# Two-level Strassen-Winograd graph kernel: issue order of the first block sums, residual buffers of the layer-0 projections, and placement of the row-to-hidden transposes

A Trainium2 kernel in Tile, reviewed for correctness before it was run.

## The reference

~~~python
import numpy as np
import jax
import jax.numpy as jnp
def _softmax(x, axis=-1):
    return jax.nn.softmax(x, axis=axis)
def _gelu(x):
    return jax.nn.gelu(x, approximate=True)
def _silu(x):
    return jax.nn.silu(x)
def _sigmoid(x):
    return jax.nn.sigmoid(x)
def _layernorm(x, axis=-1, eps=1e-5):
    m = jnp.mean(x, axis=axis, keepdims=True)
    v = jnp.var(x, axis=axis, keepdims=True)
    return (x - m) / jnp.sqrt(v + eps)
def _scatter_add(tgt, idx, src, axis=0):
    return tgt.at[idx].add(src)
def _segment_sum(src, seg, n):
    return jax.ops.segment_sum(src, seg, n)
kernel_name = 'mk_adj_resnorm_d2_adj_128_c4e846'
def setup_inputs(seed: int = 0):
    np.random.seed(seed)
    _w = jnp.asarray
    def _rec_inputs():
        import jax
        import jax.numpy as jnp
        _gk = jax.random.key(seed)
        x = -0.0003929 + 0.9999 * jax.random.normal(jax.random.fold_in(_gk, 1), (16, 1024, 128), jnp.float32)
        _a = jax.random.bernoulli(jax.random.fold_in(_gk, 2), 0.015625, (1024, 1024))
        _a = jnp.logical_or(_a, jnp.swapaxes(_a, -1, -2))
        _a = jnp.logical_or(_a, jnp.eye(1024, dtype=bool))
        _af = _a.astype(jnp.float32)
        _af = _af * jax.random.uniform(jax.random.fold_in(_gk, 3), (1024, 1024), jnp.float32, 0.05, 0.00012207)
        adj = _af
        return x, adj
    x, adj = _rec_inputs()
    def _L0_gnn_setup():
        import jax, jax.numpy as jnp
        import numpy as np
        key = jax.random.key(seed)
        k1, k2, k3, k4 = jax.random.split(key, 4)
        B, N, F_in, F_out = (16, 8192, 128, 128)
        x = jax.random.normal(k1, (B, N, F_in), dtype=jnp.float32)
        adj = jax.random.uniform(k2, (N, N), dtype=jnp.float32) / N
        stdv = 1.0 / np.sqrt(F_in)
        weight = jax.random.uniform(k3, (F_in, F_out), dtype=jnp.float32, minval=-stdv, maxval=stdv)
        bias = jax.random.uniform(k4, (F_out,), dtype=jnp.float32, minval=-stdv, maxval=stdv)
        return {'x': x, 'adj': adj, 'weight': weight, 'bias': bias}
    _L0_gnn_all = _L0_gnn_setup()
    _L0_gnn_in = {k: v for k, v in _L0_gnn_all.items() if k in ('weight', 'bias', )}
    del _L0_gnn_all
    def _L1_gnn_setup():
        import jax, jax.numpy as jnp
        import numpy as np
        B, N, D = (32, 1024, 128)
        TIME_STEP = 5
        key = jax.random.key(seed)
        ks = jax.random.split(key, 12)
        s2 = 1.0 / np.sqrt(2 * D)
        s1 = 1.0 / np.sqrt(D)
        return {'input': jax.random.normal(ks[0], (B, N, D), jnp.float32), 'in_matrix': jax.random.uniform(ks[1], (N, N), jnp.float32), 'out_matrix': jax.random.uniform(ks[2], (N, N), jnp.float32), 'w3_w': jax.random.normal(ks[3], (D, 2 * D), jnp.float32) * s2, 'w3_b': jnp.zeros((D,), jnp.float32), 'u3_w': jax.random.normal(ks[4], (D, D), jnp.float32) * s1, 'u3_b': jnp.zeros((D,), jnp.float32), 'w4_w': jax.random.normal(ks[5], (D, 2 * D), jnp.float32) * s2, 'w4_b': jnp.zeros((D,), jnp.float32), 'w5_w': jax.random.normal(ks[6], (D, 2 * D), jnp.float32) * s2, 'w5_b': jnp.zeros((D,), jnp.float32), 'u5_w': jax.random.normal(ks[7], (D, D), jnp.float32) * s1, 'u5_b': jnp.zeros((D,), jnp.float32), 'time_step': TIME_STEP}
    _L1_gnn_all = _L1_gnn_setup()
    _L1_gnn_in = {k: v for k, v in _L1_gnn_all.items() if k in ('w3_w', 'w3_b', 'u3_w', 'u3_b', 'w4_w', 'w4_b', 'w5_w', 'w5_b', 'u5_w', 'u5_b', )}
    del _L1_gnn_all
    return {
        "x": x,
        "adj": adj,
        "L0_gnn_weight": _L0_gnn_in["weight"],
        "L0_gnn_bias": _L0_gnn_in["bias"],
        "L1_gnn_w3_w": _L1_gnn_in["w3_w"],
        "L1_gnn_w3_b": _L1_gnn_in["w3_b"],
        "L1_gnn_u3_w": _L1_gnn_in["u3_w"],
        "L1_gnn_u3_b": _L1_gnn_in["u3_b"],
        "L1_gnn_w4_w": _L1_gnn_in["w4_w"],
        "L1_gnn_w4_b": _L1_gnn_in["w4_b"],
        "L1_gnn_w5_w": _L1_gnn_in["w5_w"],
        "L1_gnn_w5_b": _L1_gnn_in["w5_b"],
        "L1_gnn_u5_w": _L1_gnn_in["u5_w"],
        "L1_gnn_u5_b": _L1_gnn_in["u5_b"],
    }
def reference(x, adj, L0_gnn_weight, L0_gnn_bias, L1_gnn_w3_w, L1_gnn_w3_b, L1_gnn_u3_w, L1_gnn_u3_b, L1_gnn_w4_w, L1_gnn_w4_b, L1_gnn_w5_w, L1_gnn_w5_b, L1_gnn_u5_w, L1_gnn_u5_b):
    import jax
    import jax.numpy as jnp
    def _L0_gnn_ref(x, adj, weight, bias):
        import jax, jax.numpy as jnp
        import numpy as np
        support = jnp.einsum('bnf,fo->bno', x, weight)
        output = jnp.einsum('nm,bmo->bno', adj, support)
        return output + bias
    def _L1_gnn_ref(input, in_matrix, out_matrix, w3_w, w3_b, u3_w, u3_b, w4_w, w4_b, w5_w, w5_b, u5_w, u5_b, time_step):
        import jax, jax.numpy as jnp
        import numpy as np
        B, N, D = (32, 1024, 128)
        TIME_STEP = 5
        def step(h, _):
            m_in = jnp.einsum('nm,bmd->bnd', in_matrix, h)
            m_out = jnp.einsum('nm,bmd->bnd', out_matrix, h)
            av = jnp.concatenate([m_in, m_out], axis=-1)
            u3 = h @ u3_w.T + u3_b
            z = jax.nn.sigmoid(av @ w3_w.T + w3_b + u3)
            r = jax.nn.sigmoid(av @ w4_w.T + w4_b + u3)
            hv = jnp.tanh(av @ w5_w.T + w5_b + (r * h @ u5_w.T + u5_b))
            h = (1.0 - z) * h + z * hv
            return (h, None)
        h, _ = jax.lax.scan(step, input, None, length=time_step)
        return h
    x = _layernorm(x + _L0_gnn_ref(x, adj, L0_gnn_weight, L0_gnn_bias), axis=-1)
    x = _layernorm(x + _L1_gnn_ref(x, adj, adj, L1_gnn_w3_w, L1_gnn_w3_b, L1_gnn_u3_w, L1_gnn_u3_b, L1_gnn_w4_w, L1_gnn_w4_b, L1_gnn_w5_w, L1_gnn_w5_b, L1_gnn_u5_w, L1_gnn_u5_b, 5), axis=-1)
    return x
~~~

## The kernel before

This version deadlocked:

~~~text
DeadlockException: Deadlock detected!
Tile pa_67_x0_335 (needed by I-345, InstMatmult from kernel.py::257) is waiting for a slot of tag 'a' of pool 'ps_m' (bufs=1); all of that tag's slots are held by pa_3_x0_308.
If the tiles on a line above must be live at the same time, raise bufs= for their tag or give some of them another tag.
  line 499, in kernel: with _tile.TileContext(nc) as tc:
~~~

~~~python
from collections import deque
from contextlib import ExitStack
import concourse.bass as bass
import concourse.tile as tile
from concourse import mybir
from concourse.bass import ts
from concourse.masks import make_identity
from concourse._compat import with_exitstack
F32 = mybir.dt.float32
AF = mybir.ActivationFunctionType
ALU = mybir.AluOpType
EPS = 1e-5
STEPS = 5
QUAD = 4
@with_exitstack
def kernel_body(
    ctx: ExitStack,
    tc: tile.TileContext,
    x: bass.AP,
    adj: bass.AP,
    w0: bass.AP,
    b0: bass.AP,
    w3_w: bass.AP,
    w3_b: bass.AP,
    u3_w: bass.AP,
    u3_b: bass.AP,
    w4_w: bass.AP,
    w4_b: bass.AP,
    w5_w: bass.AP,
    w5_b: bass.AP,
    u5_w: bass.AP,
    u5_b: bass.AP,
    out: bass.AP,
):
    nc = tc.nc
    B, N, D = x.shape
    P = 128
    C = N // P
    HALF = N // 2
    QT = N // 4
    CH = C // 2
    assert D == P and N == 1024 and B % QUAD == 0
    NQ = B // QUAD
    PSUM = bass.MemoryType.PSUM
    const = ctx.enter_context(tc.tile_pool(name="const", bufs=1))
    work = ctx.enter_context(tc.tile_pool(name="work", bufs=1))
    dram = ctx.enter_context(tc.tile_pool(name="dram", bufs=1, space=bass.MemoryType.DRAM))
    ps_m = ctx.enter_context(tc.tile_pool(name="ps_m", bufs=1, space=PSUM))
    ps_g = ctx.enter_context(tc.tile_pool(name="ps_g", bufs=3, space=PSUM))
    rows = const.tile([P, QUAD, C, D], F32, name="rows")
    hid = const.tile([P, QUAD, N], F32, name="hid")
    agg = const.tile([P, QUAD, N], F32, name="agg")
    tsum = const.tile([P, 4, 2, CH, D], F32, name="tsum")
    first = const.tile([P, 2, N], F32, name="first")
    hvs = const.tile([P, 2, HALF], F32, name="hvs")
    inner = [const.tile([P, 4, 2, 2, D], F32, name=f"inner{i}") for i in range(2)]
    ypad = [const.tile([P, C, D], F32, name=f"ypad{i}") for i in range(2)]
    z_of = [tsum[:, i].rearrange("p k c d -> p (k c d)") for i in (1, 0)]
    rh_of = [tsum[:, i].rearrange("p k c d -> p (k c d)") for i in (2, 3)]
    hid_rows = hid.rearrange("p b (c d) -> p b c d", c=C)
    saved = dram.tile([B, P, N], F32, name="saved")
    seeded = [ps_m.tile([P, HALF], F32, name=f"seeded{i}") for i in range(2)]
    pb = ps_m.tile([P, HALF], F32, name="pb")
    def bank(name):
        return ps_g.tile([P, HALF], F32, tag="g", name=name)
    def as_rows(b, src):
        return src[b].rearrange("(p c) d -> p c d", c=C)
    def load(q, dst, src_of, ks=range(QUAD)):
        for k in ks:
            nc.sync.dma_start(dst[:, k], src_of(q * QUAD + k))
    def x_rows(b):
        return as_rows(b, x)
    def saved_rows(b):
        return saved[b].rearrange("p (c d) -> p c d", c=C)
    queues = (nc.sync, nc.scalar)
    adj_rows = adj.rearrange("(p c) m -> c p m", c=C)
    raws = [agg[:, c] if c < CH else hid[:, c - CH] for c in range(C)]
    for h in range(2):
        for c in range(h * CH, h * CH + CH):
            queues[c % 2].dma_start(raws[c], adj_rows[c])
        for k in (2 * h, 2 * h + 1):
            queues[k % 2].dma_start(rows[:, k], x_rows(k))
    ident = const.tile([P, P], F32, name="ident")
    make_identity(nc, ident)
    blk = [const.tile([P, 2, CH, HALF], F32, name=f"a{i}") for i in range(2)]
    s1 = const.tile([P, CH, HALF], F32, name="s1")
    s2 = const.tile([P, CH, HALF], F32, name="s2")
    s4 = const.tile([P, CH, HALF], F32, name="s4")
    outer = {
        1: blk[0][:, 0], 2: blk[0][:, 1], 3: s4, 4: blk[1][:, 1], 5: s1, 6: s2, 7: blk[1][:, 0],
    }
    e12 = const.tile([P, 2, 4, 2, QT], F32, name="e12")
    extra = {n: const.tile([P, 3, 2, QT], F32, name=f"e{n}") for n in range(3, 8)}
    extra.update({1: e12[:, 0], 2: e12[:, 1]})
    def quarter(n, i, j):
        return outer[n][:, 2 * j : 2 * j + 2, ts(i, QT)]
    left = {}
    for n in outer:
        e = extra[n]
        left[n] = {
            1: quarter(n, 0, 0), 2: quarter(n, 0, 1), 3: e[:, 2], 4: quarter(n, 1, 1),
            5: e[:, 0], 6: e[:, 1], 7: e[:, 3] if n < 3 else quarter(n, 1, 0),
        }
    def left_sums(a11, a12, a21, a22, s1, s2, s3, s4):
        nc.vector.tensor_add(s1, a21, a22)
        nc.vector.tensor_sub(s2, s1, a11)
        nc.vector.tensor_sub(s4, a12, s2)
        nc.vector.tensor_sub(s3, a11, a21)
    def inner_left(n):
        lt = left[n]
        left_sums(lt[1], lt[2], quarter(n, 1, 0), lt[4], lt[5], lt[6], lt[7], lt[3])
    def inner_left_12():
        a = [[blk[0][:, :, 2 * j : 2 * j + 2, ts(i, QT)] for j in range(2)] for i in range(2)]
        left_sums(*a[0], *a[1], e12[:, :, 0], e12[:, :, 1], e12[:, :, 3], e12[:, :, 2])
    def turn_adj(c):
        cols = raws[c].rearrange("p (q k) -> p k q", k=C)
        i, at = divmod(c, CH)
        for j in range(2):
            pt = bank(f"pt_adj_{c}_{j}")
            pt3 = pt.rearrange("p (k q) -> p k q", k=CH)
            for k in range(CH):
                nc.tensor.transpose(pt3[:, k, :], cols[:, j * CH + k, :], ident)
            dst = blk[i][:, j, :, ts(at, P)]
            if j == 0 and i == 0:
                nc.vector.tensor_copy(dst, pt3)
            else:
                nc.scalar.copy(dst, pt3)
    for t in (pb, *seeded):
        for k in range(CH):
            nc.tensor.matmul(t[:, ts(k, P)], ident, ident, start=(k == 0), stop=True,
                             skip_group_check=True)
    for c in range(CH):
        turn_adj(c)
    inner_left_12()
    w0_sb = const.tile([P, D], F32, name="w0_sb")
    b0_bc = const.tile([P, D], F32, name="b0_bc")
    bias = const.tile([P, 8], F32, name="bias")
    bz = const.tile([P, 1], F32, name="bz")
    br = const.tile([P, 1], F32, name="br")
    bh = const.tile([P, 1], F32, name="bh")
    power = const.tile([P, C], F32, name="power")
    nc.vector.memset(power, -0.5)
    w_t = {n: const.tile([P, D], F32, name=f"{n}_t") for n in ("w3", "w4", "w5", "u3", "u5")}
    def layer0_weights():
        nc.sync.dma_start(w0_sb, w0)
        nc.sync.dma_start(b0_bc, bass.AP(tensor=b0.tensor, offset=b0.offset, ap=[[0, P], [1, D]]))
    raw_of = {
        "w3": (w3_w, hvs[:, 0, : 2 * D]), "w4": (w4_w, hvs[:, 0, 2 * D :]),
        "w5": (w5_w, hvs[:, 1, : 2 * D]), "u3": (u3_w, hvs[:, 1, 2 * D : 3 * D]),
        "u5": (u5_w, hvs[:, 1, 3 * D :]),
    }
    def load_layer1_weights():
        for j, v in enumerate((w3_b, w4_b, w5_b, u3_b, u5_b)):
            nc.sync.dma_start(bias[:, j : j + 1], v[:, None])
        for w, raw in raw_of.values():
            nc.sync.dma_start(raw, w)
    def layer1_weights():
        tc.keep_in_program_order(nc.vector.tensor_add(bz, bias[:, 0:1], bias[:, 3:4]))
        nc.vector.tensor_add(br, bias[:, 1:2], bias[:, 3:4])
        nc.vector.tensor_add(bh, bias[:, 2:3], bias[:, 4:5])
        for name, (w, raw) in raw_of.items():
            if w.shape[1] == 2 * D:
                tc.keep_in_program_order(
                    nc.vector.tensor_add(raw[:, :D], raw[:, :D], raw[:, D : 2 * D])
                )
            pt = bank(f"pt_{name}")
            tc.keep_in_program_order(nc.tensor.transpose(pt[:, :P], raw[:, :D], ident))
            nc.vector.tensor_copy(w_t[name], pt[:, :P])
    def layernorm(y, tag, store, now=False):
        n = y.shape[1]
        stats = work.tile([P, n, 6], F32, tag=f"stats{n}", bufs=2, name=f"stats_{tag}")
        mv = work.tile([P, n, 2], F32, tag=f"mv{n}", bufs=2, name=f"mv_{tag}")
        for c in range(n):
            nc.vector.bn_stats(stats[:, c, :], y[:, c, :])
            nc.vector.bn_aggr(mv[:, c, :], stats[:, c, :])
        rstd = work.tile([P, n], F32, tag=f"rstd{n}", bufs=6, name=f"rstd_{tag}")
        shift = work.tile([P, n], F32, tag=f"shift{n}", bufs=6, name=f"shift_{tag}")
        nc.gpsimd.tensor_scalar(rstd, mv[:, :, 1], EPS, None, ALU.add)
        nc.gpsimd.tensor_tensor(rstd, rstd, power[:, :n], ALU.pow)
        nc.gpsimd.tensor_tensor(shift, mv[:, :, 0], rstd, ALU.mult)
        nc.gpsimd.tensor_scalar(shift, shift, -1.0, None, ALU.mult)
        def apply(c):
            return nc.scalar.activation(
                y[:, c, :], y[:, c, :], AF.Identity,
                bias=shift[:, c : c + 1], scale=rstd[:, c : c + 1],
            )
        def put():
            nc.sync.dma_start(store, y)
        if now:
            for c in range(n):
                apply(c)
            put()
        else:
            for c in range(n):
                waiting.append((slot[0], lambda c=c: tc.keep_in_program_order(apply(c))))
            waiting.append((slot[0], put))
    waiting = deque()
    slot = [0]
    def drain(n, age=3):
        slot[0] += 1
        while waiting and n > 0 and slot[0] - waiting[0][0] >= age:
            waiting.popleft()[1]()
            n -= 1
    def inner_sums(xs, dst):
        ins = nc.vector.tensor_sub(dst[0], xs(0, 1), xs(0, 0))
        nc.vector.tensor_sub(dst[1], xs(1, 1), dst[0])
        nc.vector.tensor_sub(dst[2], xs(1, 1), xs(0, 1))
        nc.vector.tensor_sub(dst[3], xs(1, 0), dst[1])
        return ins
    def blocks_of(src, ns):
        halves = src.rearrange("p b (h j c) d -> p b h j c d", h=2, j=2)
        if ns == (1, 2):
            return lambda j, k: halves[:, k, :, j]
        if ns == (3,):
            return lambda j, k: halves[:, 2 + k, 1:2, j]
        at = {(6, 7): slice(1, 3), (5, 4): slice(0, 4, 3)}[ns]
        return lambda j, k: tsum[:, at, k, 2 * j : 2 * j + 2]
    def sums_of(src, ns):
        t = inner[0 if ns in ((1, 2), (6, 7)) else 1]
        return inner_sums(blocks_of(src, ns), [t[:, i, : len(ns)] for i in range(4)])
    def outer_sums(src, early=True, late=True):
        lo, hi = src[:, 0:2], src[:, 2:4]
        if early:
            nc.vector.tensor_sub(tsum[:, 2], hi[:, :, CH:], hi[:, :, :CH])
            nc.vector.tensor_add(tsum[:, 1], tsum[:, 2], lo[:, :, :CH])
        if late:
            nc.vector.tensor_sub(tsum[:, 0], hi[:, :, :CH], lo[:, :, :CH])
            nc.vector.tensor_sub(tsum[:, 3], lo[:, :, CH:], tsum[:, 1])
    def chain(tag, src, ns, results, hooks, order=(1, 5, 6, 2, 7, 3, 4)):
        xs = blocks_of(src, ns)
        t = inner[0 if ns in ((1, 2), (6, 7)) else 1]
        w = len(ns) * QT
        right = {
            1: xs(0, 0), 2: xs(1, 0), 3: xs(1, 1), 4: t[:, 3], 5: t[:, 0], 6: t[:, 1], 7: t[:, 2],
        }
        def flat(t):
            return t[:, :w].rearrange("p (o q) -> p o q", o=len(ns))
        pa = ps_m.tile([P, HALF], F32, tag="a", name=f"pa_{tag}")
        pc = ps_m.tile([P, HALF], F32, tag="c", name=f"pc_{tag}")
        fa, fb, fc = flat(pa), flat(pb), flat(pc)
        x11, x12, x21, x22 = results(0, 0), results(0, 1), results(1, 0), results(1, 1)
        after = {
            1: lambda: nc.scalar.copy(fb, fa),
            5: lambda: nc.scalar.copy(x22, fc),
            6: lambda: nc.scalar.copy(x12, fb),
            2: lambda: nc.scalar.copy(x11, fa),
            7: lambda: nc.vector.tensor_add(x22, fb, x22),
            3: lambda: nc.vector.tensor_add(x12, fc, x12),
            4: lambda: nc.scalar.copy(x21, fb),
        }
        bank_of = {1: pa, 2: pa, 5: pc, 3: pc, 6: pb, 7: pb, 4: pb}
        for a in order:
            for hook in hooks.get(a, ()):
                hook()
            for o, n in enumerate(ns):
                for c in range(2):
                    nc.tensor.matmul(
                        bank_of[a][:, ts(o, QT)], right[a][:, o, c, :], left[n][a][:, c, :],
                        start=(a in (1, 5) and o == 0 and c == 0), stop=(c == 1),
                        skip_group_check=True,
                    )
            with tc.high_priority():
                after[a]()
            drain(3 if len(ns) == 2 else 1)
        for hook in hooks.get("end", ()):
            hook()
    def aggregate(tag, src, hooks):
        c12 = agg[:, 2:4, :HALF]
        room = src.rearrange("p b c d -> p b (c d)")
        def two(t):
            return t.rearrange("p (k n) -> p k n", k=2)
        def into(t):
            v = t.rearrange("p o (k i n) -> p o k i n", k=2, i=2)
            return lambda i, k: v[:, :, k, i]
        chain(f"12_{tag}", src, (1, 2), into(first), hooks.get(12, {}))
        sums_of(src, (6, 7))
        nc.vector.tensor_add(agg[:, 0:2, :HALF], two(first[:, 0]), two(first[:, 1]))
        chain(
            f"3_{tag}", src, (3,), lambda i, k: agg[:, 2 + k : 3 + k, ts(i, QT)], hooks.get(3, {}),
        )
        sums_of(src, (5, 4))
        p6, p7, p5, p4 = (room[:, k] for k in range(4))
        chain(f"67_{tag}", src, (6, 7), into(room[:, 0:2]), hooks.get(67, {}))
        nc.vector.tensor_add(p6, p6, first[:, 0])
        nc.vector.tensor_add(p7, p7, p6)
        nc.vector.tensor_add(c12, c12, two(p6))
        chain(
            f"54_{tag}", src, (5, 4), into(room[:, 2:4]), hooks.get(54, {}),
            order=(1, 5, 6, 2, 7, 4, 3),
        )
        for dst, a, b in ((0, p7, p4), (1, p7, p4), (2, p7, p5), (3, p7, p5)):
            cols = ts(dst % 2, HALF)
            nc.vector.tensor_add(agg[:, dst, HALF:], a[:, cols], b[:, cols])
            if dst >= 2:
                nc.vector.tensor_add(agg[:, dst, :HALF], agg[:, dst, :HALF], p5[:, cols])
    def project(q, k, y):
        b = q * QUAD + k
        for h in range(2):
            po = seeded[h]
            po3 = po.rearrange("p (k d) -> p k d", k=CH)
            with tc.high_priority():
                nc.scalar.copy(po3, b0_bc[:, None, :].broadcast_to([P, CH, D]))
            for c in range(CH):
                nc.tensor.matmul(
                    po3[:, c, :], agg[:, k, ts(h * CH + c, P)], w0_sb, start=False, stop=True,
                    skip_group_check=True,
                )
            with tc.high_priority():
                nc.vector.tensor_add(y[:, ts(h, CH), :], po3, y[:, ts(h, CH), :])
        layernorm(y, f"0_{b}", saved_rows(b))
    def gate_half(tag, k, h):
        z, rh = z_of[k % 2], rh_of[k % 2]
        cols = ts(h, HALF)
        pu = bank(f"pu_{tag}_{k}_{h}")
        pz = seeded[h]
        nc.tensor.matmul(
            pu, w_t["u3"], hid[:, k, cols], start=True, stop=True, skip_group_check=True
        )
        nc.scalar.copy(pz, pu)
        nc.tensor.matmul(
            pu, w_t["w4"], agg[:, k, cols], start=False, stop=True, skip_group_check=True
        )
        nc.scalar.activation(rh[:, cols], pu, AF.Sigmoid, bias=br)
        nc.vector.tensor_mul(rh[:, cols], rh[:, cols], hid[:, k, cols])
        nc.tensor.matmul(
            pz, w_t["w3"], agg[:, k, cols], start=False, stop=True, skip_group_check=True
        )
        nc.scalar.activation(z[:, cols], pz, AF.Sigmoid, bias=bz)
    def gates(tag, k):
        for h in range(2):
            gate_half(tag, k, h)
    def update(tag, k):
        z, rh = z_of[k % 2], rh_of[k % 2]
        for h in range(2):
            cols = ts(h, HALF)
            ph = bank(f"ph_{tag}_{k}_{h}")
            nc.tensor.matmul(ph, w_t["w5"], agg[:, k, cols], start=True, stop=False)
            nc.tensor.matmul(ph, w_t["u5"], rh[:, cols], start=False, stop=True)
            hv = hvs[:, h]
            nc.scalar.activation(hv, ph, AF.Tanh, bias=bh)
            nc.vector.tensor_sub(hv, hv, hid[:, k, cols])
            nc.vector.tensor_mul(hv, hv, z[:, cols])
            nc.vector.tensor_add(hid[:, k, cols], hid[:, k, cols], hv)
    def turn(name, src):
        pt = bank(name)
        pt3 = pt.rearrange("p (k q) -> p k q", k=CH)
        for c in range(CH):
            nc.tensor.transpose(pt3[:, c, :], src(c), ident)
        return pt3
    def back_to_rows(tag, k):
        for h in range(2):
            pt = turn(f"pt_{tag}_{k}_{h}", lambda c: hid[:, k, ts(h * CH + c, P)])
            nc.scalar.copy(rows[:, k, ts(h, CH), :], pt)
    def to_hidden(q, k):
        for h in range(2):
            pt = turn(f"pt0_{q}_{k}_{h}", lambda c: rows[:, k, h * CH + c, :])
            nc.scalar.copy(hid[:, k, ts(h, HALF)], pt.rearrange("p k q -> p (k q)"))
    def finish(q, k, y, now=False, parts=1):
        b = q * QUAD + k
        dst = as_rows(b, out)
        for h in range(2):
            cols = ts(h, CH)
            pt = turn(f"pt1_{b}_{h}", lambda c: hid[:, k, ts(h * CH + c, P)])
            with tc.high_priority():
                nc.vector.tensor_add(y[:, cols, :], pt, y[:, cols, :])
            if parts == 2:
                layernorm(y[:, cols, :], f"1_{b}_{h}", dst[:, cols, :], now)
        if parts == 1:
            layernorm(y, f"1_{b}", dst, now)
    def call(f, *args):
        return lambda: f(*args)
    def projections(q):
        room = rooms[q % 2]
        ys = [ypad[0], ypad[1], room[:, 0], room[:, 1]]
        for k in (2, 3):
            nc.sync.dma_start(ys[k], x_rows(q * QUAD + k))
        return {a: [call(project, q, k, ys[k])] for k, a in enumerate((5, 2, 3, "end"))}
    rooms = [rows, hid_rows]
    def turn_rest():
        for c in range(CH, C):
            turn_adj(c)
    def outer_left():
        left_sums(outer[1], outer[2], outer[7], outer[4], s1, s2, outer[7], s4)
        inner_left(3)
    for q in range(NQ):
        room = rooms[q % 2]
        hooks = {}
        if q == 0:
            hooks[12] = {
                5: [turn_rest],
                6: [outer_left, call(sums_of, rows, (3,))],
                7: [call(outer_sums, rows), call(inner_left, 6), call(inner_left, 7)],
            }
            hooks[67] = {1: [call(inner_left, 5), call(inner_left, 4)]}
            layer0_weights()
            tc.keep_in_program_order(sums_of(rows, (1, 2)))
        else:
            hooks[12] = projections(q - 1)
            hooks[12][6] = [call(sums_of, room, (3,)), call(outer_sums, room, False, True)]
        def fetch(q=q):
            drain(99, 0)
            for k in range(2):
                nc.sync.dma_start(ypad[k], x_rows(q * QUAD + k))
            if q + 1 < NQ:
                load(q + 1, rooms[(q + 1) % 2], x_rows)
            else:
                load(0, rows, saved_rows)
            if q == 0:
                load_layer1_weights()
        def ahead(room):
            sums_of(room, (1, 2))
            outer_sums(room, True, False)
        hooks.setdefault(67, {})["end"] = [fetch]
        hooks[54] = {7: [call(ahead, rooms[(q + 1) % 2])]}
        if q == 1:
            hooks[54][4] = [layer1_weights]
        aggregate(f"x{q}", room, hooks)
    y_of = [ypad[0], ypad[1], hvs.rearrange("p h (c d) -> p (h c) d", c=CH), ypad[0]]
    def finish_early(q, k):
        nc.sync.dma_start(y_of[k], saved_rows(q * QUAD + k))
        finish(q, k, y_of[k])
    for q in range(NQ):
        for s in range(STEPS):
            tag = f"{q}_{s}"
            if s == 0:
                hooks = {54: {}}
                if q == 0:
                    hooks[12] = projections(NQ - 1)
                    hooks[12][6] = [call(sums_of, rows, (3,)), call(outer_sums, rows, False, True)]
                else:
                    load(q, rows, saved_rows)
                    sums_of(rows, (1, 2))
                    sums_of(rows, (3,))
                    outer_sums(rows)
                    hooks[12] = {
                        a: [call(finish_early, q - 1, k)] for k, a in ((1, 5), (2, 2), (3, "end"))
                    }
                hooks[3] = {6: [call(to_hidden, q, 0)], 7: [call(to_hidden, q, 1)]}
                hooks[67] = {6: [call(to_hidden, q, 2)], 7: [call(to_hidden, q, 3)]}
                hooks[67]["end"] = [call(drain, 99, 0)]
            else:
                def rest(tag=tag):
                    back_to_rows(tag, 3)
                    sums_of(rows, (3,))
                    outer_sums(rows)
                hooks = {12: {6: [call(back_to_rows, tag, 2)], 7: [rest]}, 54: {}}
            hooks[54][4] = [call(gate_half, tag, 0, 0)]
            aggregate(tag, rows, hooks)
            at = f"{q}_{s + 1}"
            last = s == STEPS - 1
            end = last and q == NQ - 1
            if end:
                load(q, rows, saved_rows)
            gate_half(tag, 0, 1)
            gates(tag, 1)
            update(tag, 0)
            gates(tag, 2)
            update(tag, 1)
            if end:
                finish(q, 0, rows[:, 0], True)
            elif last:
                finish_early(q, 0)
            else:
                back_to_rows(at, 0)
            gates(tag, 3)
            update(tag, 2)
            if not last:
                back_to_rows(at, 1)
                sums_of(rows, (1, 2))
            if end:
                with tc.high_priority():
                    update(tag, 3)
                for k in (1, 2):
                    finish(q, k, rows[:, k], True)
                finish(q, 3, rows[:, 3], True, 2)
            else:
                update(tag, 3)
_INS = [
    "x", "adj", "L0_gnn_weight", "L0_gnn_bias",
    "L1_gnn_w3_w", "L1_gnn_w3_b", "L1_gnn_u3_w", "L1_gnn_u3_b", "L1_gnn_w4_w", "L1_gnn_w4_b",
    "L1_gnn_w5_w", "L1_gnn_w5_b", "L1_gnn_u5_w", "L1_gnn_u5_b",
]
_OUTS = [((16, 1024, 128), "float32")]
def kernel(**inputs):
    import numpy as _np
    import concourse.bacc as _bacc
    import concourse.tile as _tile
    from concourse import mybir as _mybir
    from concourse.bass_utils import run_bass_kernel_spmd as _run
    nc = _bacc.Bacc("TRN2", target_bir_lowering=False, num_devices=1)
    arrays, args = {}, []
    for name in _INS:
        a = _np.ascontiguousarray(inputs[name])
        arrays[f"in_{name}_dram"] = a
        args.append(nc.dram_tensor(f"in_{name}_dram", a.shape, _mybir.dt.from_np(a.dtype), kind="ExternalInput").ap())
    for i, (shape, dtype) in enumerate(_OUTS):
        dt = _mybir.dt.from_np(_np.dtype(dtype))
        args.append(nc.dram_tensor(f"out_{i}_dram", shape, dt, kind="ExternalOutput").ap())
    with _tile.TileContext(nc) as tc:
        kernel_body(tc, *args)
    r = _run(nc, [arrays], core_ids=[0])
    got = tuple(r.results[0][f"out_{i}_dram"] for i in range(len(_OUTS)))
    return got[0]
~~~

## The change

The kernel multiplies the adjacency by four batches at a time with a two-level Winograd scheme. It interleaves the previous quad's projection, layernorm and transposes as hooks between matmul groups. This revision queues the first `sums_of(rows, (1, 2))` behind the last vector instruction of `inner_left_12` through `tc.issue_after`, instead of pinning one returned instruction. It also moves the residual rows of batches 2 and 3 into `room[:, 2]` and `room[:, 3]`, and runs `to_hidden` for those batches late in the 67 chain, once their deferred layernorms have been issued.

~~~diff
--- before.py
+++ after.py
@@ -104,15 +104,15 @@
     def left_sums(a11, a12, a21, a22, s1, s2, s3, s4):
         nc.vector.tensor_add(s1, a21, a22)
         nc.vector.tensor_sub(s2, s1, a11)
         nc.vector.tensor_sub(s4, a12, s2)
-        nc.vector.tensor_sub(s3, a11, a21)
+        return nc.vector.tensor_sub(s3, a11, a21)
     def inner_left(n):
         lt = left[n]
         left_sums(lt[1], lt[2], quarter(n, 1, 0), lt[4], lt[5], lt[6], lt[7], lt[3])
     def inner_left_12():
         a = [[blk[0][:, :, 2 * j : 2 * j + 2, ts(i, QT)] for j in range(2)] for i in range(2)]
-        left_sums(*a[0], *a[1], e12[:, :, 0], e12[:, :, 1], e12[:, :, 3], e12[:, :, 2])
+        return left_sums(*a[0], *a[1], e12[:, :, 0], e12[:, :, 1], e12[:, :, 3], e12[:, :, 2])
     def turn_adj(c):
         cols = raws[c].rearrange("p (q k) -> p k q", k=C)
         i, at = divmod(c, CH)
         for j in range(2):
@@ -130,9 +130,9 @@
             nc.tensor.matmul(t[:, ts(k, P)], ident, ident, start=(k == 0), stop=True,
                              skip_group_check=True)
     for c in range(CH):
         turn_adj(c)
-    inner_left_12()
+    last_left = inner_left_12()
     w0_sb = const.tile([P, D], F32, name="w0_sb")
     b0_bc = const.tile([P, D], F32, name="b0_bc")
     bias = const.tile([P, 8], F32, name="bias")
     bz = const.tile([P, 1], F32, name="bz")
@@ -201,13 +201,12 @@
         while waiting and n > 0 and slot[0] - waiting[0][0] >= age:
             waiting.popleft()[1]()
             n -= 1
     def inner_sums(xs, dst):
-        ins = nc.vector.tensor_sub(dst[0], xs(0, 1), xs(0, 0))
+        nc.vector.tensor_sub(dst[0], xs(0, 1), xs(0, 0))
         nc.vector.tensor_sub(dst[1], xs(1, 1), dst[0])
         nc.vector.tensor_sub(dst[2], xs(1, 1), xs(0, 1))
         nc.vector.tensor_sub(dst[3], xs(1, 0), dst[1])
-        return ins
     def blocks_of(src, ns):
         halves = src.rearrange("p b (h j c) d -> p b h j c d", h=2, j=2)
         if ns == (1, 2):
             return lambda j, k: halves[:, k, :, j]
@@ -216,9 +215,9 @@
         at = {(6, 7): slice(1, 3), (5, 4): slice(0, 4, 3)}[ns]
         return lambda j, k: tsum[:, at, k, 2 * j : 2 * j + 2]
     def sums_of(src, ns):
         t = inner[0 if ns in ((1, 2), (6, 7)) else 1]
-        return inner_sums(blocks_of(src, ns), [t[:, i, : len(ns)] for i in range(4)])
+        inner_sums(blocks_of(src, ns), [t[:, i, : len(ns)] for i in range(4)])
     def outer_sums(src, early=True, late=True):
         lo, hi = src[:, 0:2], src[:, 2:4]
         if early:
             nc.vector.tensor_sub(tsum[:, 2], hi[:, :, CH:], hi[:, :, :CH])
@@ -370,9 +369,9 @@
     def call(f, *args):
         return lambda: f(*args)
     def projections(q):
         room = rooms[q % 2]
-        ys = [ypad[0], ypad[1], room[:, 0], room[:, 1]]
+        ys = [ypad[0], ypad[1], room[:, 2], room[:, 3]]
         for k in (2, 3):
             nc.sync.dma_start(ys[k], x_rows(q * QUAD + k))
         return {a: [call(project, q, k, ys[k])] for k, a in enumerate((5, 2, 3, "end"))}
     rooms = [rows, hid_rows]
@@ -392,9 +391,10 @@
                 7: [call(outer_sums, rows), call(inner_left, 6), call(inner_left, 7)],
             }
             hooks[67] = {1: [call(inner_left, 5), call(inner_left, 4)]}
             layer0_weights()
-            tc.keep_in_program_order(sums_of(rows, (1, 2)))
+            with tc.issue_after(last_left.ins):
+                sums_of(rows, (1, 2))
         else:
             hooks[12] = projections(q - 1)
             hooks[12][6] = [call(sums_of, room, (3,)), call(outer_sums, room, False, True)]
         def fetch(q=q):
@@ -435,10 +435,11 @@
                     hooks[12] = {
                         a: [call(finish_early, q - 1, k)] for k, a in ((1, 5), (2, 2), (3, "end"))
                     }
                 hooks[3] = {6: [call(to_hidden, q, 0)], 7: [call(to_hidden, q, 1)]}
-                hooks[67] = {6: [call(to_hidden, q, 2)], 7: [call(to_hidden, q, 3)]}
-                hooks[67]["end"] = [call(drain, 99, 0)]
+                hooks[67] = {
+                    4: [call(to_hidden, q, 2)], "end": [call(drain, 99, 0), call(to_hidden, q, 3)],
+                }
             else:
                 def rest(tag=tag):
                     back_to_rows(tag, 3)
                     sums_of(rows, (3,))
~~~

## The check

The check is the build for the chip, then a run in the instruction-level simulator with its race detector on. The run must end, and the outputs must be finite and agree with the reference within bounds. The ways it can end:

A. it passes
B. a data race: two accesses to the same memory (SBUF, PSUM or DRAM) that nothing orders, a PSUM bank conflict among them
C. a semaphore race: a wait that different increments can meet, or an increment or clear that is not ordered with a wait and can change what the wait sees
D. deadlock or hang: instructions wait on each other for ever, whether the build finds the cycle, the simulator stops, or the run times out
E. NaN or inf turns up in an output or on the way
F. wrong values: finite, but they differ from the reference by more than the check allows
G. a read of memory that was never written or still holds another tile's data, or an access out of bounds
H. the build refuses the kernel: no space, an operand or instruction that the hardware rules do not allow, or a check of the builder such as low-precision accumulation
I. the chip stops the program with an error

## The review, before the run

**Slots and the earlier deadlock.** The old code called `keep_in_program_order` on the first of four subtractions after all four had been traced. The fourth reads `dst[1]`, which reads `dst[0]`. An edge from the newest vector instruction back to the first would therefore be a cycle.

The message fits that reading. Without `inner[0]`, steps 5, 6, 7, 3 and 4 of chain 12 stop, while steps 1 and 2 free `pa_12`. `pa_3` is then written, but its `fb` copy waits for `pb`, so `pa_67` starves.

Now `issue_after(last_left.ins)` points all four subtractions at an instruction traced before them. The remaining pins wrap a single, just-traced instruction.

All other lifetimes nest in program order:
- `pa` and `pc` live inside one chain, and no hook opens another chain.
- Each `g` bank is evacuated within its helper.
- At most four deferred layernorms are outstanding against six `rstd` and `shift` slots.

**Deferred layernorms against `hid`.** This is the place that deserves the least trust. In step `0_0`, `projections(3)` uses `hid_rows[:, 2]` and `hid_rows[:, 3]` as `y`, and `to_hidden` later overwrites them. Each layernorm queues 9 items with age 3.
- Chain 12 pushes k0 at slot 1, k1 at 3, k2 at 5 and k3 at 7. It pops 3 at each of its last four steps, which finishes k0 and three items of k1.
- Chain 3 pops one per step, which finishes k1 and one item of k2.
- Chain 67 pops 3 per step. After a=6, k2 is complete, including its `put`.
- `to_hidden(q, 2)` runs before a=4, the last step, so it is safe. `to_hidden(q, 3)` runs after `drain(99, 0)` in the same `"end"` list.

`to_hidden` for 0 and 1 touches `hid[:, 0:2]`, which no longer holds a residual. All four read `rows` before they are overwritten. Chain 67 writes only `room[:, 0:2]`, after chain 3, and chain 54 writes `room[:, 2:4]`.

**Residual loads.** The loads into `room[:, 2]` and `room[:, 3]` are traced after the final additions that read `p5` and `p4`. `fetch` drains everything before it refills that room.

In layer 1, `ypad[0]` is reused for k=3 at chain 12 `"end"`. The k=0 items leave at the third, fourth and fifth steps. `hvs` is drained at 67 `"end"`, before the next `update`.

**PSUM bits.** The Trainium skill's page "PSUM — Partial Sum Buffer" says a ScalarE write leaves the written bits alone and that a starting matmul clears its whole bank. `pb` and `seeded` get their bits from the identity matmuls and never see `start=True` again, so seeded accumulation adds. In `pa` and `pc`, only the first matmul starts; the second column group finds clear bits and overwrites. Same-bank accesses to one tensor stay serialized. There are exactly eight banks: two `seeded`, `pb`, `a`, `c`, three `g`.

**Algebra.** `inner_sums` yields T1, T2, T3 and -T4, so adding step 4 gives U3 - M4. The outer `tsum` order matches `slice(1, 3)` and `slice(0, 4, 3)`. In-place S3 is written last in `left_sums`. `tsum` entries reused for `z` and `rh` in the 54 hook are 1 and 2, while the chain reads 0 and 3. Summing the two halves of `w3`, `w4` and `w5` is valid because both adjacency arguments are equal.

**Space.** SBUF comes to about 212,640 bytes per partition with 32-byte rounding. The skill's page "SBUF — State Buffer" gives about 208 KiB usable, 212,992 bytes. That fits by a few hundred bytes, and the change adds no tile.

**Rest.** Every read region is written first. Vector instructions take at most one PSUM input, and operands start at partition 0. fp32 with two Winograd levels should stay within ordinary bounds. Data and DMA ordering is generated from tile accesses, and the deferred work is traced before each overwrite. The remaining doubt is whether `.ins` is the form `issue_after` expects, and the thin SBUF margin.

A 0.81, B 0.02, C 0.01, D 0.06, E 0.01, F 0.03, G 0.02, H 0.04, I 0.00

Forecast: A

## The result

The version passed the check.

## Why

**Issue order of the first sums.** In code order, `pa_3_x0` is created by the chain for product 3, and `pa_67_x0` by the following chain. In the deadlocked version the holder is `pa_3_x0` and the later `pa_67_x0` waits for its slot.

The old line was `tc.keep_in_program_order(sums_of(rows, (1, 2)))`. Here `sums_of` returned the first of four subtractions, so the pin came after all four were traced. The fourth reads `dst[1]`, which reads `dst[0]`. If the pin adds an edge from the newest earlier vector instruction, that edge closes a cycle through the first, second and fourth, and their parts of `inner[0]` are never produced.

Steps 5, 6 and 4 of chain 12 read those parts, and step 7 follows step 6 in `pb`. Steps 1 and 2 read nothing from `inner[0]`, so `pa_12` is released and `pa_3` is written. Its copy `nc.scalar.copy(fb, fa)` then waits for `pb`, which still has chain 12 readers to come. This accounts for the message.

The new line, `with tc.issue_after(last_left.ins):`, ties all four subtractions to an instruction traced before them, so its edges can only run forward.

**Residuals against `to_hidden`.** The deferred layernorms are issued by `drain`, so only the order of tracing protects their buffer. A layernorm queues nine items. In step `0_0`, chain 12 takes nine items of k=0 and three of k=1. Chain 3 takes the other six of k=1 and one of k=2. Chain 67 takes three per step:
- k=2 stands at 4 after a=1 and at 7 after a=5, and is done after a=6.
- k=3 is done after a=3.

`4: [call(to_hidden, q, 2)]` runs after both are done. `to_hidden(q, 3)` follows `drain(99, 0)` in its list.

The same count shows what the earlier placement would have done. With residuals in `room[:, 0]` and `room[:, 1]`, `to_hidden(q, 0)` at chain 3, a=6, would have overwritten `hid[:, 0]` before any item of k=2 was issued. With the new rooms but the old hooks, `to_hidden(q, 2)` at a=6 of chain 67 would have run with one `apply` and the `put` outstanding. By the code, either would give wrong values with no race, since the late `apply` is correctly ordered after the overwrite. Neither variant was run; the deadlock stopped the old version at the build.

**The other limit.** `to_hidden(q, 3)` reads `rows[:, 3]`, and chain 54 writes `room[:, 2:4]`. The `"end"` list of chain 67 is traced before chain 54. Moving the call past chain 54 would transpose products instead of rows.

**Loads into the new rooms.** `projections(q - 1)` issues its loads after the previous aggregate's final additions, which read `p5` and `p4` in those slots. `fetch` calls `drain(99, 0)` before the room is refilled.

**Seeded accumulation.** The identity matmuls set the written bits of `pb` and `seeded`, and no later matmul into them starts a group. A stray `start=True` in `project` or on `pz` would drop the seed.

**Not settled.** Three edits were made together and no run separates them. The stalled tiles belong to `x0`, before `projections` is first called, which points to the issue-order edit. The exact effect of `keep_in_program_order` is not shown, and neither is the distance of the outputs from the bounds.

## On a chip

The seeded sums in `pb` and `seeded` need ScalarE writes to leave the written bits set; the Trainium skill's page "PSUM — Partial Sum Buffer" reports this as measured on trn2, but no chip run of this kernel is shown. Its page "ScalarE: Activation LUTs" says the activation functions are table approximations. No chip timing of this kernel is shown.

## The review in hindsight

The forecast was right. The deciding work was the count of deferred items, "After a=6, k2 is complete, including its `put`", set against the new hook positions, together with the remark that the `issue_after` target was traced before the four subtractions.

One gap is real. The review counted only the new placement. The same numbers applied to the removed lines would have shown that `to_hidden(q, 0)` in chain 3 and `to_hidden(q, 2)` at a=6 of chain 67 were traced too early for the old rooms and the new rooms respectively. That would have explained why the second and third edits belong together, and that the deadlock was hiding a value fault.

Its account of the deadlock depends on a behaviour of `keep_in_program_order` that no printed line states. It agrees with the message but remains an inference. The two closing doubts, the form of `.ins` and the SBUF margin, were closed by the build.

## What to carry to other kernels

When work is deferred through a queue, count its items step by step and compare the last one with the first later write to its buffer. Generated ordering follows the order of tracing, so a late item is ordered correctly and still computes on the wrong data. When an ordering pin is added, check that its target was traced before everything it holds back, including the instructions that depend on the pinned one. After a build-time deadlock is removed, review the values afresh, because nothing past the build has been tested.
